# A change to a kernel

A Trainium2 kernel in raw Bass. Each change is traced through the code before it is run; then its result is given, and at the end why.

## The inputs

The reference program's inputs, by name, type and shape:

~~~text
x: float32 [4, 256, 256]
cond_2048: float32 [4, 256]
L0_cond_W_emb: float32 [256, 512]
L0_cond_b_emb: float32 [512]
L0_cond_g_norm: float32 [256]
L0_cond_W_qkv: float32 [256, 768]
L0_cond_g_q: float32 [16]
L0_cond_g_k: float32 [16]
L0_cond_W_out: float32 [256, 256]
L0_attn_W_qkv: float32 [256, 768]
L0_attn_W_out: float32 [256, 256]
L0_attn_b_out: float32 [256]
L0_ffn_w_gate: float32 [256, 1024]
L0_ffn_w_up: float32 [256, 1024]
L0_ffn_w_down: float32 [1024, 256]
L1_cond_W_ih: float32 [256, 768]
L1_cond_W_hh: float32 [256, 768]
L1_cond_b_ih: float32 [768]
L1_cond_b_hh: float32 [768]
L1_attn_w_qkv: float32 [256, 768]
L1_attn_w_o: float32 [256, 256]
L1_cond2_rms_weight: float32 [256]
L1_cond2_Wk: float32 [256, 256]
L1_cond2_Wo: float32 [256, 256]
L1_cond2_ln_gamma: float32 [256]
L1_cond2_ln_beta: float32 [256]
L1_ffn_Wr: float32 [256, 1]
L1_ffn_br: float32 [1]
L1_ffn_W1: float32 [256, 1024]
L1_ffn_b1: float32 [1024]
L1_ffn_W2: float32 [1024, 256]
L1_ffn_b2: float32 [256]
~~~

## The kernel

This version passes the check below. Parts that the changes do not touch are left out, as marked.

~~~python
from contextlib import ExitStack
import numpy as np
import concourse.bass as bass
from concourse import mybir
ALU = mybir.AluOpType
ACT = mybir.ActivationFunctionType
AX = mybir.AxisListType
F32 = mybir.dt.float32
BF16 = mybir.dt.bfloat16
I32 = mybir.dt.int32
RMAX = bass.bass_isa.ReduceOp.max
P = 128
B, S, D = 4, 256, 256
NH, HD = 16, 16
KC = D // P
ST = S // P
TOK = B * S
NT = TOK // P
FF = 1024
FC = FF // P
HC = NH * 32 // P
NBLK = 8
TOPK = S // 8
FP8_MAX = 448.0
EXP_BITS = 0x7F800000
C_ID = 0
C_TIE = C_ID + P
C_CAUS = C_TIE + ST * S
C_SLOT = C_CAUS + P
C_PART = C_SLOT + P
C_BASE = C_PART + KC
C_ROT = C_BASE + NT
C_ALL = C_ROT + ST * 2 * 2 * HD
# ... lines 34 to 53 left out
def build(nc, d, out):
    ctx = ExitStack()
    with ctx:
        def sb(name, shape, dt=F32):
            return ctx.enter_context(nc.sbuf_tensor(name, shape, dt))
        def psum(name, shape=(P, 512), dt=F32):
            return ctx.enter_context(nc.psum_tensor(name, list(shape), dt))
        def sem(name):
            return ctx.enter_context(nc.semaphore(name))
        cst = sb("cst", [P, C_ALL])
        w_emb = sb("w_emb", [P, KC, 2 * D])
        w_qkv1 = sb("w_qkv1", [P, KC, 3 * D])
        w_out1 = sb("w_out1", [P, KC, D])
        w_qkv2 = sb("w_qkv2", [P, KC, 3 * D])
# ... lines 68 to 79 stand in the diff
        g_norm = sb("g_norm", [P, KC])
        g_qk = sb("g_qk", [P, 2, HD])
        b_out2 = sb("b_out2", [P, KC])
        b_rz = sb("b_rz", [P, 2, 2 * D])
        b_n = sb("b_n", [P, KC])
        bhn = sb("bhn", [P, KC, 32])
        xT = sb("xT", [P, KC, TOK])
        big = sb("big", [P, NT, 3 * D])
        x_tok = big[:, :, 0:D]
        xr_tok = big[:, :, D:2 * D]
# ... lines 90 to 99 stand in the diff
            lhs = " ".join(names)
            return work[:, at:at + n].rearrange(f"p ({lhs}) -> p {lhs}", **dict(zip(names, shape)))
        aT = sb("aT", [P, KC, S])
        oT = sb("oT", [P, KC, S])
        yT = sb("yT", [P, KC, S])
# ... lines 105 to 110 left out
        qkp = sb("qkp", [P, ST, 2 * NH, 32])
# ... lines 112 to 114 left out
        probs_b = sb("probs_b", [P, 4, 512])
# ... lines 116 to 124 left out
        banks8 = psum("banks8", (P, 8 * 512))
        bank = [banks8[:, 512 * k:512 * (k + 1)] for k in range(8)]
        pS, pT, pO, pM = bank[0:2], bank[2:4], bank[4], bank[5:8]
        pSQ, pSK, pQR, pOV = pM, pS, pT[0], (pT[1], pO)
        ident = cst[:, C_ID:C_ID + P]
# ... lines 130 to 143 left out
        zero8 = sb("zero8", [P, ST, 4])
        nraw = sb("nraw", [P, ST, NH])
# ... lines 146 to 171 stand in the diff
        pre_n = sb("pre_n", [P, 16])
        zz = sb("zz", [P, 192])
        signs = sb("signs", [P, 2])
        nzh = sb("nzh", [P, 24])
        ld_x = sem("ld_x")
        ld_c = sem("ld_c")
        ld_w1 = sem("ld_w1")
        rd_pe, rd_act, rd_dve, rd_pool = sem("rd_pe"), sem("rd_act"), sem("rd_dve"), sem("rd_pool")
        dve_step, act_step, pool_step = sem("dve_step"), sem("act_step"), sem("pool_step")
# ... lines 181 to 187 left out
        s_o, s_ot, s_otc, s_proj, s_y, s_qkv2, s_qkv2c = (sem(n) for n in ("s_o", "s_ot", "s_otc", "s_proj", "s_y", "s_qkv2", "s_qkv2c"))
        s_out = sem("s_out")
        s_ptr, s_ptc, s_over = sem("s_ptr"), sem("s_ptc"), sem("s_over")
# ... lines 191 to 199 stand in the diff
        (f_wt, f_wtc, f_x3, f_x3c, f_keys, f_ks, f_kms, f_kr, f_score, f_srow, f_sh, f_aexp, f_att, f_attb, f_attd, f_proj, f_projc,
         f_yT, f_y, f_var, f_rs8, f_dg, f_lb, f_lx, f_sel, f_wrow, f_fx, f_fxc, f_selT, f_selTc, f_h1, f_wsh, f_wexp, f_tw, f_twc,
         f_gelu, f_ol, f_xw, f_sc, f_out) = (sem("f_" + n) for n in (
# ... lines 203 to 209 left out
        LD_F, LD_B = 11, 7
# ... lines 211 to 218 stand in the diff
        ks, kscr, xw = (work[:, 4096 + D * n:4096 + D * (n + 1)] for n in range(3))
        fxT = part(4096 + 3 * D, KC, P)
# ... lines 221 to 231 left out
        def next_round(eng, n):
            for s in (rd_pe, rd_act, rd_dve, rd_pool):
                eng.wait_ge(s, n)
        def end_round(eng, last, n, rd):
            eng.wait_ge(last, n)
            eng.sem_inc(rd, 1)
        def keep_warm(n, bank):
            for _ in range(n):
                nc.tensor.matmul(bank[:, :], zero16[:, 0:P], zero16[:, :], start=True, stop=True, skip_group_check=True)
        def attn_pe(pe, base, i, causal=False, form=None, LEAD=8, ahead=None):
            n0, g0 = (i + base) * NH, (i + base) * (NH // 4)
# ... lines 243 to 274 left out
            def rows(g):
                if form is None:
                    pe.wait_ge(s_max, n0 + (4 * g + 4))
                else:
                    pe.wait_ge(s_split, i * (NH // 4) + (g + 1))
                for t in range(ST):
                    mm = nc.tensor.transpose(view(pQR)[:, t * P:(t + 1) * P], qkp[:, t, 4 * g:4 * g + 4, :].rearrange("p h e -> p (h e)"),
                                             ident if form is None else ident16[:, :])
                mm.then_inc(s_qr, 1)
# ... lines 284 to 462 left out
        class Chain:
            def __init__(self, eng, s, n0=0):
                self.eng, self.s, self.n0, self.n = eng, s, n0, 0
            def done(self, ins):
                self.n += 1
                ins.then_inc(self.s, 1)
                self.eng.wait_ge(self.s, self.n0 + self.n)
# ... lines 470 to 514 left out
        def phase2_dve(v, n1):
# ... lines 516 to 541 left out
            with v.Fori(0, B) as i:
                N = 5
# ... lines 544 to 552 left out
                for c in range(KC):
                    ch.done(nc.vector.scalar_tensor_tensor(xT[:, c, bass.ds(i * S, S)], pT[1][:, c * S:(c + 1) * S], b_out2[:, c:c + 1],
                                                           xT[:, c, bass.ds(i * S, S)], ALU.add, ALU.add))
                v.sem_inc(rd_dve, 1)
# ... lines 557 to 686 stand in the diff
            return h_ring[:, h_at(t):h_at(t) + 24].rearrange("p (b x) -> p b x", b=B)[:, :, 3 * c + 2]
        def blocks(a, e, w=2):
# ... lines 689 to 709 stand in the diff
                    for j in range(4):
                        mm = nc.tensor.matmul(bank[32 * j:32 * j + B, 0:64], h_col(t, c),
# ... lines 712 to 775 stand in the diff
                nc.scalar.activation(gate_z[:, :], bank_z[:, 0:64], ACT.Sigmoid, scale=-1.0).then_inc(g_sz, 1)
                if t + 1 < S:
                    seed_r(t + 1)
                act.wait_ge(g_pn, t + 1)
# ... lines 780 to 818 stand in the diff
                nc.vector.memset(a[:, :], 0.0).then_inc(g_zero, 1)
            v.wait_ge(g_zero, 5)
            for n in range(2):
# ... lines 822 to 828 stand in the diff
            v.wait_ge(g_zero, 9)
            v.sem_inc(g_h, 1)
# ... lines 831 to 840 stand in the diff
                if t == 0:
                    v.wait_ge(g_nd, 1)
                nc.vector.transpose(blocks(npair[:, 16 * (t % RING):16 * (t % RING) + 128], 0), bank_n[:, 0:64].rearrange("p (m n) -> p m n", m=KC)).then_inc(g_tn, 1)
                v.wait_ge(g_sr, t + 1)
# ... lines 845 to 850 left out
                v.wait_ge(g_th, t + 1)
                v.wait_ge(g_tz, t + 1)
# ... lines 853 to 865 stand in the diff
                    pe.wait_ge(s_stage3, n)
                for o, w0, w1 in ((pM[t][:, :], 0, 2 * D), (pM[2][:, t * D:(t + 1) * D], 2 * D, 3 * D)):
# ... lines 868 to 885 left out
        def phase5_act(act):
            next_round(act, 14)
            with act.Fori(0, B) as i:
# ... lines 889 to 893 left out
                nc.scalar.copy(oT[:, :, :].rearrange("p a b -> p (a b)"), pT[0][:, :]).then_inc(s_otc, 1)
                end_round(act, s_otc, i + 9, rd_act)
# ... lines 896 to 907 stand in the diff
            heads = lambda a: a.rearrange("p (n h e) -> p n h e", n=2, e=HD)
            def rotate(ch, n, tiles):
                if 0 in tiles:
                    ch.done(nc.vector.memset(qkp[:, :, 0:NH, HD], 0.0))
                for t in tiles:
# ... lines 913 to 915 left out
                    src, a, b = heads(pM[t][:, :]), heads(tmp[:, t, :]), heads(sq[:, t, :])
# ... lines 917 to 924 left out
            with v.Fori(0, B) as i:
                N = 5
# ... lines 927 to 1137 left out
        def _(sp):
# ... lines 1139 to 1160 left out
            with nc.allow_non_contiguous_dma(reason="small vectors by partition"):
                sp.dma_start(b_n[:, :], cols(d["L1_cond_b_ih"][2 * D:3 * D])).then_inc(ld_b, 16)
                sp.dma_start(b1[:, :], cols(d["L1_ffn_b1"])).then_inc(ld_f, 16)
            for t, a in ((rmsw, d["L1_cond2_rms_weight"]), (qrow, d["cond_2048"][1, :]), (gamma, d["L1_cond2_ln_gamma"]),
                         (beta, d["L1_cond2_ln_beta"]), (wr, d["L1_ffn_Wr"].rearrange("a b -> (a b)")), (b2, d["L1_ffn_b2"]),
# ... lines 1166 to 1180 stand in the diff
                for b in range(B):
# ... lines 1182 to 1187 stand in the diff
            for n in range(4):
                sp.wait_ge(f_out, n + 1)
                sp.dma_start(o_d[:, 2 * n:2 * n + 2, :], lx[:, 2 * n:2 * n + 2, :]).then_inc(s_out, 16)
            sp.wait_ge(s_out, 16 * 4)
        @block.tensor
        def _(pe):
# ... lines 1194 to 1202 left out
            for n in range(8):
                src, c, hf = (x_tok, xr_tok)[n // 4], n // 2 % 2, n % 2
# ... lines 1205 to 1283 left out
        def _(pool):
# ... lines 1285 to 1287 left out
            nc.gpsimd.tensor_tensor(rstd[:, :], nrm[:, 0, 0:NT], half[:, 0:NT], ALU.pow).then_inc(s_rstd, 1)
# ... lines 1289 to 1294 stand in the diff
                nc.gpsimd.tensor_copy(aT[:, :, :], xnT[:, :, bass.ds(nxt * S, S)]).then_inc(s_stage, 1)
                end_round(pool, s_stage, i + 2, rd_pool)
            phase2_pool(pool)
        @block.vector
        def _(v):
# ... lines 1300 to 1352 left out
            chain.done(nc.vector.tensor_tensor(wt1[:, :, :], ix[:, :, :], x0[:, :, :], ALU.subtract))
            chain.done(nc.vector.tensor_scalar(wt0[:, :, :], wt1[:, :, :], -1.0, 1.0, ALU.mult, ALU.add))
# ... lines 1355 to 1360 stand in the diff
            with v.Fori(0, B) as i:
                N = 9
# ... lines 1363 to 1398 left out
~~~

## The check

Each version is built for the chip and then run in the instruction-level simulator with its race detector on. The run must end, and the outputs must be finite and agree with the reference within bounds. A version can fail by a data race, a semaphore race, a deadlock, NaN or inf, wrong values, a read of memory that it has not written, or a refusal by the build. The simulator fills memory that was never written with NaN and refuses most reads of bytes that still belong to an earlier tile. The race detector takes semaphore waits and drains, with what follows from them, as order. Queue order serves between TensorE's matmuls and transposes, except in the row-tile case below; on another engine it does not order a compute instruction's write after an earlier compute instruction's read, whatever the distance. It also counts as data races, when nothing orders them, two engines on one PSUM bank and 32-partition quadrant, reads included; two matmuls from different row tiles of one tiling mode into one bank and quadrant; and two Pool instructions in which different Q7 cores both read or both write the same 16 partitions, the cores being counted from each operand's start partition. A wait on an engine's compute instruction covers its earlier compute instructions. Most reads of SBUF or PSUM bytes last written under another tensor's name are refused, padding included.

## Change 1, to the kernel above

~~~diff
--- before.py
+++ after.py
@@ -68,12 +68,14 @@
         w_out2 = sb("w_out2", [P, KC, D])
         w_gate = sb("w_gate", [P, KC, FF])
         shared = sb("shared", [P, 4 * HC * S])
-        w_up = shared[:, 0:KC * FF].rearrange("p (c n) -> p c n", c=KC)
+        w_kt = shared[:, 0:KC * FF].rearrange("p (c n) -> p c n", c=KC)
         w_down = shared[:, KC * FF:].rearrange("p (c n) -> p c n", c=FC)
         kz = [shared[:, j * HC * S:(j + 1) * HC * S].rearrange("p (c n) -> p c n", c=HC) for j in range(4)]
         w_ih = sb("w_ih", [P, KC, 3 * D])
         w_hh = w_qkv2[:, :, :].rearrange("p k (g n) -> p k g n", g=3)
         w_qkv3 = w_qkv1
+        up_flat = w_qkv1[:, :, :].rearrange("p k n -> p (k n)")
+        w_up = [up_flat[:, 512 * n:512 * (n + 1)] for n in range(3)] + [w_out1[:, :, :].rearrange("p k n -> p (k n)")]
         w_out3 = sb("w_out3", [P, KC, D])
         condT = sb("condT", [P, KC, B])
         b_emb = sb("b_emb", [P, 4])
@@ -90,10 +92,15 @@
         big_flat = big[:, :, :].rearrange("p a b -> p (a b)")
         g_tok = [big_flat[:, 4096 + 512 * k:4608 + 512 * k] for k in range(2)]
         xnT = sb("xnT", [P, KC, TOK])
-        hist = xnT[:, :, :].rearrange("p c (b t) -> p (c b) t", b=B)
+        RING, TILE, TILES, G2_DMAS = 64, 32, S // 32, 16
+        xn_flat = xnT[:, :, :].rearrange("p c n -> p (c n)")
+        hist = xn_flat.rearrange("p (t c b u) -> p t c b u", t=TILES, c=KC, b=B)
+        xg = xn_flat.rearrange("p (t c n) -> p t c n", t=TILES, c=KC)
+        grids = sb("grids", [P, 4 * B * S])
+        grid, x0, wt0, wt1 = (grids[:, B * S * n:B * S * (n + 1)].rearrange("p (b s) -> p b s", b=B) for n in range(4))
         work = sb("work", [P, 6144])
         npair = work[:, 4096:5248]
-        g_row = [a.rearrange("p (u g n) -> p u g n", u=32, g=2) for a in (big_flat[:, 0:4096], work[:, 0:4096])]
+        g_row = [a.rearrange("p (u g n) -> p u g n", u=32, g=2) for a in (big_flat[:, 0:4096], grids[:, :])]
         def part(at, *shape):
             n = int(np.prod(shape))
             names = "abc"[:len(shape)]
@@ -146,26 +153,18 @@
         zero16 = sb("zero16", [P, 512], BF16)
         later16 = sb("later16", [P, P], BF16)
         rinv2 = sb("rinv2", [P, ST, NH])
-        grid = sb("grid", [P, B, S])
         ix = grid
-        x0 = sb("x0", [P, B, S])
-        wt0 = sb("wt0", [P, B, S])
-        wt1 = sb("wt1", [P, B, S])
         ix1 = grid
-        gmat = oT
-        gm1 = yT
-        sg = [part(512 * k, 512) for k in range(2)]
-        hid = part(1024, FF)
+        hid, sgm, kept = (work[:, FF * n:FF * (n + 1)] for n in range(3))
+        keptT = part(3 * FF, FC, P)
         win = sb("win", [P, FF // 4, 4], BF16)
         c1p = sb("c1p", [P, FF // 4, 5], BF16)
         c2p = sb("c2p", [P, FF // 4, 2], BF16)
         c3p = sb("c3p", [P, FF // 4, 1], BF16)
-        kept = [part(2048 + FF * k, FF) for k in range(2)]
-        keptT = part(4096, FC, S)
-        h_abs = probs_b[:, 0:2, :].rearrange("p a b -> p (a b)")
-        bias_rz = sb("bias_rz", [P, 2 * D])
-        RING, TILE, TILES = 64, 32, S // 32
+        bias_rz = b_rz[:, 0, :]
         h_ring = sb("h_ring", [P, 24 * (RING + 1)])
+        gmats = [a.rearrange("p (k s) -> p k s", k=KC) for a in (w_emb[:, 0, :], w_emb[:, 1, :], h_ring[:, 0:512], h_ring[:, 512:1024])]
+        gm1 = h_ring[:, 1024:1536].rearrange("p (k s) -> p k s", k=KC)
         gate_r = sb("gate_r", [P, 64])
         gate_z = sb("gate_z", [P, 64])
         zr = sb("zr", [P, 16])
@@ -191,9 +190,9 @@
         s_rinv, s_rinv2, s_split = sem("s_rinv"), sem("s_rinv2"), sem("s_split")
         ld_b, ld_ud, ld_w2 = sem("ld_b"), sem("ld_ud"), sem("ld_w2")
         s_am, s_gmax, s_v8 = sem("s_am"), sem("s_gmax"), sem("s_v8")
-        s_gm, s_xg, s_xgc, s_gu, s_silu, s_hm, s_hs, s_hst, s_hstc, s_down, s_x2 = (sem(n) for n in (
-            "s_gm", "s_xg", "s_xgc", "s_gu", "s_silu", "s_hm", "s_hs", "s_hst", "s_hstc", "s_down", "s_x2"))
-        ld_hh, ld_w3, ld_f, g_zero = sem("ld_hh"), sem("ld_w3"), sem("ld_f"), sem("g_zero")
+        (e_grid, e_gm, e_xg, e_xgc, e_gate, e_up, e_sig, e_gc, e_uc, e_hid, e_kept, e_tr, e_trc, e_dn, e_x2, p_step, gm_step) = (sem("e_" + n) for n in (
+            "grid gm xg xgc gate up sig gc uc hid kept tr trc dn x2 pstep gmstep").split())
+        ld_hh, ld_w3, ld_f, g_zero, g_zero5 = sem("ld_hh"), sem("ld_w3"), sem("ld_f"), sem("g_zero"), sem("g_zero5")
         s_stage3, s_qkv3 = sem("s_stage3"), sem("s_qkv3")
         g_h, g_hist, g_rm, g_nm, g_zm, g_tr, g_tn, g_tz, g_sr, g_sz, g_th, g_pn, g_zh, g_gi, g_ni, g_gd, g_nd, g_act, g_g2, g_sdr, g_sdn, g_sdz, g_open, g_row0 = (sem("g_" + n) for n in (
             "h hist rm nm zm tr tn tz sr sz th pn zh gi ni gd nd act g2 sdr sdn sdz open row0").split())
@@ -211,8 +210,8 @@
         wk = w_emb[:, 0, :].rearrange("p (c n) -> p c n", c=KC)
         wo = w_emb[:, 1, :].rearrange("p (c n) -> p c n", c=KC)
         w_1, w_2 = w_gate, w_down
-        wkT = w_up[:, 0, 0:2 * D].rearrange("p (c n) -> p c n", c=KC)
-        woT = w_up[:, 0, 2 * D:4 * D].rearrange("p (c n) -> p c n", c=KC)
+        wkT = w_kt[:, 0, 0:2 * D].rearrange("p (c n) -> p c n", c=KC)
+        woT = w_kt[:, 0, 2 * D:4 * D].rearrange("p (c n) -> p c n", c=KC)
         ycT = xnT
         x3, ln, lx = (big[:, :, n * D:(n + 1) * D] for n in range(3))
         dg, sel, selT, h1T = (part(1024 * n, NT, P) for n in range(4))
@@ -557,130 +556,8 @@
                 assert ch.n == N, ch.n
             n2 = chain.n0 + chain.n + B * N
             phase3_dve(v, n2)
-        def phase3_pe(pe):
-            def resample(n, b0):
-                pe.wait_ge(s_gm, n)
-                for m in range(KC):
-                    for k in range(KC):
-                        mm = nc.tensor.matmul(pT[1][:, m * S:(m + 1) * S], gmat[:, k, m * P:(m + 1) * P], xT[:, k, b0],
-                                              start=(k == 0), stop=(k == KC - 1), skip_group_check=True)
-                mm.then_inc(s_xg, 1)
-            next_round(pe, 9)
-            resample(1, slice(0, S))
-            pe.wait_ge(ld_ud, 16 * 2)
-            with pe.Fori(0, B) as i:
-                nxt = pe.snap(((i + 1) % B) * S)
-                pe.wait_ge(s_xgc, i + 1)
-                pe.wait_ge(rd_act, i + 9)
-                for t in range(ST):
-                    for n in range(2):
-                        u = 2 * t + n
-                        if u >= 2:
-                            pe.wait_ge(s_silu, i * 4 + (u - 1))
-                            pe.wait_ge(s_hm, i * 4 + (u - 1))
-                        for bank, w in ((pS[n], w_gate), (pT[n], w_up)):
-                            for k in range(KC):
-                                mm = nc.tensor.matmul(bank[:, :], aT[:, k, t * P:(t + 1) * P], w[:, k, n * 512:(n + 1) * 512],
-                                                      start=(k == 0), stop=(k == KC - 1))
-                        mm.then_inc(s_gu, 1)
-                def by_hidden(t):
-                    for c in range(FC):
-                        mm = nc.tensor.transpose(pM[1 + c // 4][:, (c % 4) * P:(c % 4 + 1) * P], kept[t][:, c * P:(c + 1) * P], ident)
-                    mm.then_inc(s_hst, 1)
-                def down(t):
-                    pe.wait_ge(s_hstc, i * 2 + (t + 1))
-                    for m in range(KC):
-                        for c in range(FC):
-                            mm = nc.tensor.matmul((pM[0], pO)[t][:, m * P:(m + 1) * P], w_down[:, c, m * P:(m + 1) * P],
-                                                  keptT[:, c, t * P:(t + 1) * P], start=(c == 0), stop=(c == FC - 1), skip_group_check=True)
-                    mm.then_inc(s_down, 1)
-                keep_warm(8, pM[1])
-                pe.wait_ge(s_hs, i * 2 + 1)
-                pe.wait_ge(s_hm, i * 4 + 4)
-                by_hidden(0)
-                resample(i + 2, bass.ds(nxt, S))
-                down(0)
-                pe.wait_ge(s_hs, i * 2 + 2)
-                by_hidden(1)
-                down(1)
-                end_round(pe, s_down, i * 2 + 2, rd_pe)
-            gru_pe(pe)
-        def phase3_act(act):
-            act.wait_ge(ld_b, 16 * LD_B)
-            next_round(act, 9)
-            with act.Fori(0, B) as i:
-                for u in range(4):
-                    act.wait_ge(s_gu, i * 4 + (u + 1))
-                    if u >= 2:
-                        act.wait_ge(s_hm, i * 4 + (u - 1))
-                    nc.scalar.activation(sg[u % 2], pS[u % 2][:, :], ACT.Silu).then_inc(s_silu, 1)
-                for t in range(ST):
-                    act.wait_ge(s_hst, i * 2 + (t + 1))
-                    for b in range(2):
-                        a = nc.scalar.copy(keptT[:, 4 * b:4 * b + 4, t * P:(t + 1) * P], pM[1 + b][:, :].rearrange("p (c s) -> p c s", c=4))
-                    a.then_inc(s_hstc, 1)
-                end_round(act, s_hstc, i * 2 + 2, rd_act)
-            gru_act(act)
-        def phase3_pool(pool):
-            with pool.Fori(0, B) as i:
-                next_round(pool, i + 9)
-                pool.sem_inc(rd_pool, 1)
-            gru_pool(pool)
-        def phase3_dve(v, n2):
-            chain = Chain(v, dve_step, n2)
-            v.wait_ge(ld_b, 16 * LD_B)
-            chain.done(nc.vector.tensor_tensor(bias_rz[:, :], b_rz[:, 0, :], b_rz[:, 1, :], ALU.add))
-            quad = lambda a: a.rearrange("p (g e) -> p g e", e=4)
-            def resampling(ch, b):
-                for k in range(KC):
-                    for dst, idx, w in ((gmat, x0, wt0), (gm1, ix1, wt1)):
-                        a = nc.vector.scalar_tensor_tensor(dst[:, k:k + 1, :], idx[:, b, :], cst[:, C_PART + k:C_PART + k + 1],
-                                                           w[:, b, :], ALU.is_equal, ALU.mult)
-                ch.done(a)
-                nc.vector.tensor_tensor(gmat[:, :, :], gmat[:, :, :], gm1[:, :, :], ALU.add).then_inc(s_gm, 1)
-            def resampled(n):
-                v.wait_ge(s_xg, n)
-                nc.vector.tensor_copy(aT[:, :, :].rearrange("p a b -> p (a b)"), pT[1][:, :]).then_inc(s_xgc, 1)
-            next_round(v, 9)
-            resampling(chain, slice(0, 1))
-            resampled(1)
-            with v.Fori(0, B) as i:
-                N = 11
-                ch = Chain(v, dve_step, i * N + chain.n0 + chain.n)
-                nxt = v.snap((i + 1) % B)
-                resampling(ch, bass.ds(nxt, 1))
-                for t in range(ST):
-                    for n in range(2):
-                        u = 2 * t + n
-                        v.wait_ge(s_silu, i * 4 + (u + 1))
-                        nc.vector.tensor_tensor(hid[:, n * 512:(n + 1) * 512], sg[n], pT[n][:, :], ALU.mult).then_inc(s_hm, 1)
-                    v.wait_ge(s_hm, i * 4 + (2 * t + 2))
-                    ab = h_abs
-                    ch.done(nc.vector.tensor_scalar(ab.bitcast(I32), hid.bitcast(I32), 0x7FFFFFFF, None, ALU.bitwise_and))
-                    a4, h4 = quad(ab), quad(hid)
-                    nc.vector.tensor_tensor(c1p[:, :, 1:4], a4[:, :, 0:3], a4[:, :, 1:4], ALU.is_ge)
-                    nc.vector.tensor_tensor(c2p[:, :, :], a4[:, :, 0:2], a4[:, :, 2:4], ALU.is_ge)
-                    ch.done(nc.vector.tensor_tensor(c3p[:, :, :], a4[:, :, 0:1], a4[:, :, 3:4], ALU.is_ge))
-                    ch.done(nc.vector.tensor_tensor(win[:, :, :], c1p[:, :, 1:5], c1p[:, :, 0:4], ALU.subtract))
-                    nc.vector.tensor_tensor(win[:, :, 0:2], win[:, :, 0:2], c2p[:, :, :], ALU.add)
-                    ch.done(nc.vector.tensor_tensor(win[:, :, 2:4], win[:, :, 2:4], c2p[:, :, :], ALU.subtract))
-                    nc.vector.tensor_tensor(win[:, :, 0:1], win[:, :, 0:1], c3p[:, :, :], ALU.add)
-                    ch.done(nc.vector.tensor_tensor(win[:, :, 3:4], win[:, :, 3:4], c3p[:, :, :], ALU.subtract))
-                    for e in range(4):
-                        a = nc.vector.scalar_tensor_tensor(quad(kept[t])[:, :, e:e + 1], win[:, :, e:e + 1], float(2 - e), h4[:, :, e:e + 1],
-                                                           ALU.is_ge, ALU.mult)
-                    a.then_inc(s_hs, 1)
-                    v.wait_ge(s_hs, i * 2 + (t + 1))
-                for t in range(ST):
-                    v.wait_ge(s_down, i * 2 + (t + 1))
-                    nc.vector.tensor_tensor(xT[:, :, bass.ds(i * S + t * P, P)], (pM[0], pO)[t][:, 0:2 * P].rearrange("p (c s) -> p c s", c=KC),
-                                            xT[:, :, bass.ds(i * S + t * P, P)], ALU.add).then_inc(s_x2, 1)
-                    if t == 0:
-                        resampled(i + 2)
-                end_round(v, s_x2, i * 2 + 2, rd_dve)
-                assert ch.n == N, ch.n
-            gru_dve(v, chain.n0 + chain.n + B * N)
-        bank_r, bank_n, bank_z, bank_g, bank_i = pS[0], pS[1], pT[0], pT[1], pO
+        bank_r, bank_n, bank_z = pS[0], pS[1], pT[0]
+        bank_a, bank_b, bank_c, bank_d, bank_e = pT[1], pO, pM[0], pM[1], pM[2]
         def h_at(t):
             return 24 * (0 if t == 0 else 1 + (t - 1) % RING)
         def h_col(t, c):
@@ -689,21 +566,64 @@
             return a.rearrange("p (r m x) -> p m r x", r=32, m=KC, x=w)[:, :, :, e]
         def every(a, e, w=2):
             return a.rearrange("p (x e) -> p x e", e=w)[:, :, e]
-        def gru_pe(pe):
+        def of_tile(a, tile):
+            return a.rearrange("p (b s) -> p b s", b=B)[:, :, tile * TILE:(tile + 1) * TILE]
+        def by_token(a):
+            return a.rearrange("p (b u) -> p b u", b=B)
+        def phase3_pe(pe):
+            def resample(b):
+                pe.wait_ge(e_gm, b + 1)
+                if b >= 2:
+                    pe.wait_ge(e_xgc, b - 1)
+                for m in range(KC):
+                    for k in range(KC):
+                        mm = nc.tensor.matmul((bank_c, bank_d)[b % 2][:, m * S:(m + 1) * S], gmats[b][:, k, m * P:(m + 1) * P], xT[:, k, b * S:(b + 1) * S],
+                                              start=(k == 0), stop=(k == KC - 1), skip_group_check=True)
+                mm.then_inc(e_xg, 1)
+            def hidden_in(tile, n, up, ks=range(KC)):
+                if 0 in ks:
+                    if tile and (n, up) == (0, 0):
+                        pe.wait_ge(e_trc, 2 * tile)
+                    if tile and (n, up) == (1, 0):
+                        pe.wait_ge(e_x2, 2 * tile)
+                    if tile and (n, up) == (1, 1):
+                        pe.wait_ge(g_nd, tile)
+                bank = ((bank_c, bank_d), (bank_e, bank_b))[n][up]
+                for k in ks:
+                    mm = nc.tensor.matmul(bank[:, :], xg[:, tile, k, :], w_gate[:, k, n * 512:(n + 1) * 512] if not up else w_up[2 * k + n],
+                                          start=(k == 0), stop=(k == KC - 1), skip_group_check=True)
+                    if k == KC - 1:
+                        mm.then_inc((e_gate, e_up)[up], 1)
+            def by_hidden(tile, n):
+                pe.wait_ge(e_kept, 2 * tile + n + 1)
+                for c in range(4):
+                    mm = nc.tensor.transpose((bank_c, bank_d)[n][:, c * P:(c + 1) * P], kept[:, 512 * n + c * P:512 * n + (c + 1) * P], ident)
+                mm.then_inc(e_tr, 1)
+            def down(tile, m, cs=range(FC)):
+                if 0 in cs:
+                    pe.wait_ge(e_trc, 2 * tile + 2)
+                    if m and tile:
+                        pe.wait_ge(g_gd, 4 * tile)
+                for c in cs:
+                    mm = nc.tensor.matmul((bank_e, bank_a)[m][:, 0:P], w_down[:, c, m * P:(m + 1) * P], keptT[:, c, :],
+                                          start=(c == 0), stop=(c == FC - 1), skip_group_check=True)
+                if FC - 1 in cs:
+                    mm.then_inc(e_dn, 1)
             def rows_in(tile, k):
+                if k == 0:
+                    pe.wait_ge(e_x2, 2 * tile + 2)
                 for b in range(B):
                     at = b * S + tile * TILE
-                    mm = nc.tensor.matmul(bank_g[32 * b:32 * b + 32, :], xT[:, k, at:at + TILE], w_ih[:, k, 0:2 * D],
+                    mm = nc.tensor.matmul(bank_a[32 * b:32 * b + 32, :], xT[:, k, at:at + TILE], w_ih[:, k, 0:2 * D],
                                           start=(k == 0), stop=(k == KC - 1), skip_group_check=True)
                 if k == KC - 1:
                     mm.then_inc(g_gi, 1)
-            def cols_in(tile, m):
-                for k in range(KC):
-                    mm = nc.tensor.matmul(bank_i[:, m * P:(m + 1) * P], w_ih[:, k, 2 * D + m * P:2 * D + (m + 1) * P],
-                                          xT[:, k, :].rearrange("p (b s) -> p b s", b=B)[:, :, tile * TILE:(tile + 1) * TILE],
-                                          start=(k == 0), stop=(k == KC - 1), skip_group_check=True)
-                if m == KC - 1:
-                    mm.then_inc(g_ni, 1)
+            def cols_in(tile):
+                for m in range(KC):
+                    for k in range(KC):
+                        mm = nc.tensor.matmul(bank_b[:, m * P:(m + 1) * P], w_ih[:, k, 2 * D + m * P:2 * D + (m + 1) * P], of_tile(xT[:, k, :], tile),
+                                              start=(k == 0), stop=(k == KC - 1), skip_group_check=True)
+                mm.then_inc(g_ni, 1)
             def gate(t, bank, g, seed, done):
                 pe.wait_ge(seed, t + 1)
                 for c in range(KC):
@@ -712,64 +632,116 @@
                                               w_hh[:, c, g, :].rearrange("p (m n) -> p m n", m=KC)[:, :, 32 * j:32 * j + 32],
                                               start=False, stop=(c == KC - 1), skip_group_check=True)
                 mm.then_inc(done, 1)
-            next_round(pe, 13)
+            next_round(pe, 9)
+            for b in range(B):
+                resample(b)
+            pe.wait_ge(ld_ud, 16 * 5)
+            pe.wait_ge(e_xgc, B)
+            for n in range(2):
+                for up in range(2):
+                    hidden_in(0, n, up)
             for bank in (bank_r, bank_n, bank_z):
                 mm = nc.tensor.matmul(bank[:, 0:64], zero16[:, 0:P], zero16[:, 0:64], start=True, stop=True, skip_group_check=True)
             mm.then_inc(g_open, 1)
-            pe.wait_ge(ld_hh, 16)
+            keep_warm(6, bank_a)
+            for n in range(2):
+                by_hidden(0, n)
+            for m in range(KC):
+                down(0, m)
             for k in range(KC):
                 rows_in(0, k)
-            for m in range(KC):
-                cols_in(0, m)
+            cols_in(0)
+            for n in range(2):
+                for up in range(2):
+                    hidden_in(1, n, up)
+            pe.wait_ge(ld_hh, 16)
             for t in range(S):
                 tile, u = divmod(t, TILE)
                 pe.wait_ge(g_h, t + 1)
                 gate(t, bank_r, 0, g_sdr, g_rm)
                 gate(t, bank_n, 2, g_sdn, g_nm)
                 gate(t, bank_z, 1, g_sdz, g_zm)
-                if tile + 1 < TILES and u in (2, 4):
-                    if u == 2 and tile:
-                        pe.wait_ge(g_gd, 4 * tile + 4)
-                    rows_in(tile + 1, u // 2 - 1)
-                elif tile + 1 < TILES and u in (6, 8):
-                    if u == 6:
-                        pe.wait_ge(g_nd, tile + 1)
-                    cols_in(tile + 1, u // 2 - 3)
-                else:
-                    keep_warm(1, pM[2])
-            end_round(pe, g_zm, S, rd_pe)
+                if u in (8, 9) and tile + 1 < TILES:
+                    by_hidden(tile + 1, u - 8)
+                elif u in (11, 12, 13, 14) and tile + 1 < TILES:
+                    down(tile + 1, (u - 11) // 2, range(4 * ((u - 11) % 2), 4 * ((u - 11) % 2) + 4))
+                elif u in (16, 17) and tile + 1 < TILES:
+                    rows_in(tile + 1, u - 16)
+                elif u == 18 and tile + 1 < TILES:
+                    cols_in(tile + 1)
+                elif u in range(19, 27) and tile + 2 < TILES:
+                    hidden_in(tile + 2, (u - 19) // 4, (u - 19) // 2 % 2, [(u - 19) % 2])
+                elif u < 8 or u >= 28 or tile + 1 == TILES:
+                    keep_warm(1, bank_a)
+            pe.wait_ge(g_zm, S)
+            pe.sem_inc(rd_pe, 5)
             phase5_pe(pe)
-        def gru_act(act):
+        def phase3_act(act):
+            def regather(b):
+                act.wait_ge(e_xg, b + 1)
+                return nc.scalar.copy(xg[:, :, :, TILE * b:TILE * (b + 1)].rearrange("p t m u -> p m t u"),
+                                      (bank_c, bank_d)[b % 2][:, :].rearrange("p (m t u) -> p m t u", m=KC, t=TILES)).then_inc(e_xgc, 1)
+            def gate_sigmoid(tile, n):
+                act.wait_ge(e_gate, 2 * tile + n + 1)
+                if tile:
+                    act.wait_ge(e_kept, 2 * tile - 1 + n)
+                nc.scalar.activation(sgm[:, 512 * n:512 * (n + 1)], (bank_c, bank_e)[n][:, :], ACT.Sigmoid).then_inc(e_sig, 1)
+            def gate_copy(tile, n):
+                nc.scalar.copy(hid[:, 512 * n:512 * (n + 1)], (bank_c, bank_e)[n][:, :]).then_inc(e_gc, 1)
+            def up_copy(tile, n):
+                act.wait_ge(e_up, 2 * tile + n + 1)
+                if tile:
+                    act.wait_ge(e_tr, 2 * tile - 1 + n)
+                nc.scalar.copy(kept[:, 512 * n:512 * (n + 1)], (bank_d, bank_b)[n][:, :]).then_inc(e_uc, 1)
+            def by_hidden_out(tile, n):
+                act.wait_ge(e_tr, 2 * tile + n + 1)
+                if tile:
+                    act.wait_ge(e_dn, 2 * tile)
+                nc.scalar.copy(keptT[:, 4 * n:4 * n + 4, :].rearrange("p c s -> p (c s)"), (bank_c, bank_d)[n][:, :]).then_inc(e_trc, 1)
             def cols_out(tile, m):
+                if m == 0:
+                    act.wait_ge(g_ni, tile + 1)
                 dst = npair[:, 16 * TILE * (tile % 2):16 * TILE * (tile % 2 + 1)].rearrange("p (u b x) -> p b u x", b=B, x=4)[:, :, :, 2 * m + 1]
-                return nc.scalar.activation(dst, bank_i[:, m * P:(m + 1) * P].rearrange("p (b u) -> p b u", b=B),
-                                            ACT.Identity, bias=b_n[:, m:m + 1])
-            def seed(t, bank, rows, done):
+                a = nc.scalar.activation(dst, by_token(bank_b[:, m * P:(m + 1) * P]), ACT.Identity, bias=b_n[:, m:m + 1])
+                if m == KC - 1:
+                    a.then_inc(g_nd, 1)
+            def seed(bank, rows, done):
                 return nc.scalar.copy(bank[:, 0:64], rows).then_inc(done, 1)
             def seed_r(t):
                 if t % TILE == 0:
-                    act.wait_ge(g_g2, 256 * (t // TILE + 1))
-                seed(t, bank_r, g_row[t // TILE % 2][:, t % TILE, 0, :], g_sdr)
+                    act.wait_ge(g_g2, G2_DMAS * 16 * (t // TILE + 1))
+                seed(bank_r, g_row[t // TILE % 2][:, t % TILE, 0, :], g_sdr)
             def seed_nz(t):
-                seed(t, bank_n, bhn[:, :, :].rearrange("p m n -> p (m n)"), g_sdn)
+                seed(bank_n, bhn[:, :, :].rearrange("p m n -> p (m n)"), g_sdn)
                 if t:
                     act.wait_ge(g_sz, t)
-                seed(t, bank_z, g_row[t // TILE % 2][:, t % TILE, 1, :], g_sdz)
-            next_round(act, 13)
+                seed(bank_z, g_row[t // TILE % 2][:, t % TILE, 1, :], g_sdz)
+            act.wait_ge(ld_b, 16 * LD_B)
+            next_round(act, 9)
+            for b in range(B):
+                regather(b)
+            for n in range(2):
+                gate_sigmoid(0, n)
+                gate_copy(0, n)
+                up_copy(0, n)
+            for n in range(2):
+                by_hidden_out(0, n)
+            for m in range(KC):
+                cols_out(0, m)
+            for n in range(2):
+                gate_sigmoid(1, n)
+                gate_copy(1, n)
+                up_copy(1, n)
             act.wait_ge(g_zero, 9)
-            nc.scalar.activation(every(zr[:, :], 1), every(zr[:, :], 0), ACT.Sigmoid).then_inc(g_act, 1)
-            act.wait_ge(g_act, 1)
-            act.wait_ge(g_ni, 1)
-            for m in range(KC):
-                a = cols_out(0, m)
-            a.then_inc(g_nd, 1)
             act.wait_ge(g_open, 1)
             seed_r(0)
             seed_nz(0)
+            act.sem_inc(g_act, 1)
             for t in range(S):
                 tile, u = divmod(t, TILE)
                 act.wait_ge(g_tr, t + 1)
-                nc.scalar.activation(zr[:, :].rearrange("p (b c e) -> p c b e", b=B, c=KC)[:, :, :, 1], gate_r[:, :].rearrange("p (c x) -> p c x", c=KC)[:, :, 0:B], ACT.Sigmoid).then_inc(g_sr, 1)
+                nc.scalar.activation(zr[:, :].rearrange("p (b c e) -> p c b e", b=B, c=KC)[:, :, :, 1],
+                                     gate_r[:, :].rearrange("p (c x) -> p c x", c=KC)[:, :, 0:B], ACT.Sigmoid).then_inc(g_sr, 1)
                 act.wait_ge(g_zm, t + 1)
                 if t:
                     act.wait_ge(g_tz, t)
@@ -780,39 +752,110 @@
                 nc.scalar.activation(every(nzh[:, :], 0, 3), every(pre_n[:, :], 1), ACT.Tanh, scale=-1.0).then_inc(g_th, 1)
                 if t + 1 < S:
                     seed_nz(t + 1)
-                if tile + 1 < TILES and u in (12, 14):
-                    if u == 12:
-                        act.wait_ge(g_ni, tile + 2)
-                    a = cols_out(tile + 1, u // 2 - 6)
-                    if u == 14:
-                        a.then_inc(g_nd, 1)
-            end_round(act, g_th, S, rd_act)
+                if u in (9, 10) and tile + 1 < TILES:
+                    by_hidden_out(tile + 1, u - 9)
+                elif u in (19, 20) and tile + 1 < TILES:
+                    cols_out(tile + 1, u - 19)
+                elif u in (21, 25) and tile + 2 < TILES:
+                    gate_sigmoid(tile + 2, (u - 21) // 4)
+                elif u in (22, 26) and tile + 2 < TILES:
+                    gate_copy(tile + 2, (u - 22) // 4)
+                elif u in (23, 27) and tile + 2 < TILES:
+                    up_copy(tile + 2, (u - 23) // 4)
+            act.wait_ge(g_th, S)
+            act.sem_inc(rd_act, 5)
             phase5_act(act)
-        def gru_pool(pool):
-            next_round(pool, 13)
-            nc.gpsimd.memset(shared[:, :], 0.0).then_inc(g_hist, 1)
-            nc.gpsimd.memset(qkp[:, :, :, :], 0.0).then_inc(g_hist, 1)
-            pool.wait_ge(g_hist, 2)
-            nc.gpsimd.memset(qkp[:, :, NH:2 * NH, HD], 1.0).then_inc(g_hist, 1)
-            pool.wait_ge(g_hist, 3)
-            for tile in range(TILES):
-                pool.wait_ge(g_h, TILE * (tile + 1) + 1)
-                at = h_at(TILE * tile + 1)
-                src = h_ring[:, at:at + 24 * TILE].rearrange("p (u b c e) -> p c b u e", b=B, c=KC, e=3)[:, :, :, :, 2]
-                for c in range(KC):
-                    a = nc.gpsimd.tensor_copy(hist[:, B * c:B * (c + 1), TILE * tile:TILE * (tile + 1)], src[:, c])
-                a.then_inc(g_hist, 1)
-            end_round(pool, g_hist, 3 + TILES, rd_pool)
+        quad = lambda a: a.rearrange("p (g e) -> p g e", e=4)
+        def multiplied(eng, op, chain, tile, n):
+            h, s, k = (a[:, 512 * n:512 * (n + 1)] for a in (hid, sgm, kept))
+            eng.wait_ge(e_gc, 2 * tile + n + 1)
+            chain.done(op.tensor_tensor(h, h, s, ALU.mult))
+            eng.wait_ge(e_uc, 2 * tile + n + 1)
+            op.tensor_tensor(h, h, k, ALU.mult).then_inc(e_hid, 1)
+        def pruned(eng, chain, tile, n):
+            op = nc.vector
+            h, ab, k = (a[:, 512 * n:512 * (n + 1)] for a in (hid, sgm, kept))
+            one, two, three, w = (a[:, P * n:P * (n + 1), :] for a in (c1p, c2p, c3p, win))
+            eng.wait_ge(e_hid, 2 * tile + n + 1)
+            chain.done(op.tensor_scalar(ab.bitcast(I32), h.bitcast(I32), 0x7FFFFFFF, None, ALU.bitwise_and))
+            a4, h4 = quad(ab), quad(h)
+            op.tensor_tensor(one[:, :, 1:4], a4[:, :, 0:3], a4[:, :, 1:4], ALU.is_ge)
+            op.tensor_tensor(two, a4[:, :, 0:2], a4[:, :, 2:4], ALU.is_ge)
+            chain.done(op.tensor_tensor(three, a4[:, :, 0:1], a4[:, :, 3:4], ALU.is_ge))
+            chain.done(op.tensor_tensor(w, one[:, :, 1:5], one[:, :, 0:4], ALU.subtract))
+            op.tensor_tensor(w[:, :, 0:2], w[:, :, 0:2], two, ALU.add)
+            chain.done(op.tensor_tensor(w[:, :, 2:4], w[:, :, 2:4], two, ALU.subtract))
+            op.tensor_tensor(w[:, :, 0:1], w[:, :, 0:1], three, ALU.add)
+            chain.done(op.tensor_tensor(w[:, :, 3:4], w[:, :, 3:4], three, ALU.subtract))
+            for e in range(4):
+                a = op.scalar_tensor_tensor(quad(k)[:, :, e:e + 1], w[:, :, e:e + 1], float(2 - e), h4[:, :, e:e + 1], ALU.is_ge, ALU.mult)
+            a.then_inc(e_kept, 1)
+        def pruned_pool(pool, chain, tile, n):
+            op = nc.gpsimd
+            h, ab, k = (a[:, 512 * n:512 * (n + 1)] for a in (hid, sgm, kept))
+            h4, a4, k4 = quad(h), quad(ab), quad(k)
+            one, two, three, w = (a[:, P * n:P * (n + 1), :] for a in (c1p, c2p, c3p, win))
+            pool.wait_ge(e_hid, 2 * tile + n + 1)
+            chain.done(op.tensor_scalar(ab, h, 0.0, 2.0, ALU.is_ge, ALU.mult))
+            chain.done(op.tensor_tensor(ab, ab, h, ALU.mult))
+            chain.done(op.tensor_tensor(ab, ab, h, ALU.subtract))
+            for dst, lo, hi in ((one[:, :, 1:4], a4[:, :, 0:3], a4[:, :, 1:4]), (two, a4[:, :, 0:2], a4[:, :, 2:4]), (three, a4[:, :, 0:1], a4[:, :, 3:4])):
+                e = dst.shape[2]
+                chain.done(op.tensor_tensor(k4[:, :, 0:e], lo, hi, ALU.subtract))
+                chain.done(op.tensor_scalar(dst, k4[:, :, 0:e], 0.0, None, ALU.is_ge))
+            chain.done(op.tensor_tensor(w, one[:, :, 1:5], one[:, :, 0:4], ALU.subtract))
+            op.tensor_tensor(w[:, :, 0:2], w[:, :, 0:2], two, ALU.add)
+            chain.done(op.tensor_tensor(w[:, :, 2:4], w[:, :, 2:4], two, ALU.subtract))
+            op.tensor_tensor(w[:, :, 0:1], w[:, :, 0:1], three, ALU.add)
+            chain.done(op.tensor_tensor(w[:, :, 3:4], w[:, :, 3:4], three, ALU.subtract))
+            for e in range(4):
+                a = op.tensor_scalar(k4[:, :, e:e + 1], w[:, :, e:e + 1], float(2 - e), None, ALU.is_ge)
+            chain.done(a)
+            op.tensor_tensor(k, k, h, ALU.mult).then_inc(e_kept, 1)
+        def phase3_pool(pool):
+            chain = Chain(pool, p_step)
+            pool.wait_ge(e_kept, 2)
+            for tile in range(-1, TILES):
+                if tile + 2 < TILES:
+                    for n in range(2):
+                        multiplied(pool, nc.gpsimd, chain, tile + 2, n)
+                        pruned_pool(pool, chain, tile + 2, n)
+                if tile == TILES - 1:
+                    pool.wait_ge(e_dn, 2 * TILES)
+                    nc.gpsimd.memset(shared[:, :], 0.0).then_inc(g_zero5, 1)
+                    nc.gpsimd.memset(qkp[:, :, :, :], 0.0).then_inc(g_zero5, 1)
+                    pool.wait_ge(g_zero5, 2)
+                    nc.gpsimd.memset(qkp[:, :, NH:2 * NH, HD], 1.0).then_inc(g_zero5, 1)
+                    pool.wait_ge(g_zero5, 3)
+                if tile >= 0:
+                    pool.wait_ge(g_h, TILE * (tile + 1) + 1)
+                    at = h_at(TILE * tile + 1)
+                    src = h_ring[:, at:at + 24 * TILE].rearrange("p (u b c e) -> p c b u e", b=B, c=KC, e=3)[:, :, :, :, 2]
+                    for c in range(KC):
+                        a = nc.gpsimd.tensor_copy(hist[:, tile, c, :, :], src[:, c])
+                    a.then_inc(g_hist, 1)
+            pool.wait_ge(g_hist, TILES)
+            pool.sem_inc(rd_pool, 5)
             phase5_pool(pool)
-        def gru_dve(v, n3):
+        def phase3_dve(v, n2):
+            chain = Chain(v, dve_step, n2)
+            def grown(tile, m):
+                v.wait_ge(e_dn, 2 * tile + m + 1)
+                nc.vector.tensor_tensor(of_tile(xT[:, m, :], tile), by_token((bank_e, bank_a)[m][:, 0:P]),
+                                        of_tile(xT[:, m, :], tile), ALU.add).then_inc(e_x2, 1)
             def rows_out(tile, n):
-                return nc.vector.tensor_tensor(g_tok[tile % 2][:, P * n:P * (n + 1)], bank_g[:, P * n:P * (n + 1)],
+                if n == 0:
+                    v.wait_ge(g_gi, tile + 1)
+                return nc.vector.tensor_tensor(g_tok[tile % 2][:, P * n:P * (n + 1)], bank_a[:, P * n:P * (n + 1)],
                                                bias_rz[:, P * n:P * (n + 1)], ALU.add).then_inc(g_gd, 1)
             def keep_h(t):
                 h = every(h_ring[:, h_at(t):h_at(t) + 24], 2, 3)
                 return nc.vector.tensor_tensor(nzh[:, :].rearrange("p (x e) -> p x e", e=3)[:, :, 1:3], h.unsqueeze(2).broadcast_to([P, 8, 2]),
                                                signs[:, :].unsqueeze(1).broadcast_to([P, 8, 2]), ALU.mult).then_inc(g_zh, 1)
-            next_round(v, 13)
+            v.wait_ge(ld_b, 16 * LD_B)
+            next_round(v, 9)
+            chain.done(nc.vector.tensor_tensor(bias_rz, b_rz[:, 0, :], b_rz[:, 1, :], ALU.add))
+            v.wait_ge(e_xg, B)
             for a in g_row:
                 nc.vector.memset(a[:, :, :, :], 0.0).then_inc(g_row0, 1)
             for a in (h_ring, gate_r, zr, pre_n, zz):
@@ -822,7 +865,11 @@
                 nc.vector.memset(signs[:, n:n + 1], 1.0 - 2 * n).then_inc(g_zero, 1)
             nc.vector.memset(every(zz[:, :], 1, 3), 1.0).then_inc(g_zero, 1)
             nc.vector.tensor_copy(h_ring[:, 0:24].rearrange("p (b c e) -> p c b e", b=B, c=KC)[:, :, :, 2], condT[:, :, :]).then_inc(g_zero, 1)
-            v.wait_ge(g_gi, 1)
+            for n in range(2):
+                multiplied(v, nc.vector, chain, 0, n)
+                pruned(v, chain, 0, n)
+            for m in range(KC):
+                grown(0, m)
             for n in range(4):
                 rows_out(0, n)
             v.wait_ge(g_act, 1)
@@ -831,10 +878,10 @@
             keep_h(0)
             for t in range(S):
                 tile, u = divmod(t, TILE)
-                if tile + 1 < TILES and u in (8, 10, 12, 14):
-                    if u == 8:
-                        v.wait_ge(g_gi, tile + 2)
-                    rows_out(tile + 1, u // 2 - 4)
+                if u in (13, 15) and tile + 1 < TILES:
+                    grown(tile + 1, (u - 13) // 2)
+                elif u in (18, 19, 20, 21) and tile + 1 < TILES:
+                    rows_out(tile + 1, u - 18)
                 v.wait_ge(g_rm, t + 1)
                 nc.vector.transpose(gate_r[:, :], bank_r[:, 0:64]).then_inc(g_tr, 1)
                 v.wait_ge(g_nm, t + 1)
@@ -853,13 +900,14 @@
                 if t == 0:
                     v.wait_ge(g_zh, 1)
                 if u == 0 and tile >= 2:
-                    v.wait_ge(g_hist, 3 + tile - 1)
+                    v.wait_ge(g_hist, tile - 1)
                 nc.vector.tensor_tensor_scan(h_ring[:, h_at(t + 1):h_at(t + 1) + 24], zz[:, 0:24], nzh[:, :], 0.0, ALU.mult, ALU.subtract).then_inc(g_h, 1)
                 if t + 1 < S:
                     v.wait_ge(g_h, t + 2)
                     keep_h(t + 1)
-            end_round(v, g_h, S + 1, rd_dve)
-            phase5_dve(v, n3)
+            v.wait_ge(g_h, S + 1)
+            v.sem_inc(rd_dve, 5)
+            phase5_dve(v, chain.n0 + chain.n)
         def phase5_pe(pe):
             def project(n, t):
                 if t == 0:
@@ -896,12 +944,15 @@
             phase6_act(act)
         def phase5_pool(pool):
             next_round(pool, 14)
-            by_batch = hist[:, :, :].rearrange("p (c b) t -> p c b t", c=KC)
-            nc.gpsimd.tensor_copy(aT[:, :, :].unsqueeze(2), by_batch[:, :, 0:1, :]).then_inc(s_stage3, 1)
+            def staged(b):
+                for c in range(KC):
+                    a = nc.gpsimd.tensor_copy(aT[:, c, :].rearrange("p (t o u) -> p t o u", t=TILES, o=1), hist[:, :, c, b, :])
+                a.then_inc(s_stage3, 1)
+            staged(slice(0, 1))
             with pool.Fori(0, B) as i:
                 nxt = pool.snap((i + 1) % B)
                 pool.wait_ge(s_qkv3, i * 2 + 2)
-                nc.gpsimd.tensor_copy(aT[:, :, :].unsqueeze(2), by_batch[:, :, bass.ds(nxt, 1), :]).then_inc(s_stage3, 1)
+                staged(bass.ds(nxt, 1))
                 end_round(pool, s_stage3, i + 2, rd_pool)
             phase6_pool(pool)
         def phase5_dve(v, n3):
@@ -1166,15 +1217,14 @@
                          (brc[:, :], d["L1_ffn_br"])):
                 sp.dma_start(t, a.partition_broadcast(P)).then_inc(ld_f, 16)
             next_round(sp, 5)
+            sp.dma_start(w_down, rows(d["L0_ffn_w_down"])).then_inc(ld_ud, 16)
+            for k in range(KC):
+                for n in range(2):
+                    sp.dma_start(w_up[2 * k + n], d["L0_ffn_w_up"][k * P:(k + 1) * P, n * 512:(n + 1) * 512]).then_inc(ld_ud, 16)
             sp.dma_start(w_hh[:, :, :, :].rearrange("p k g n -> p k (g n)"), rows(d["L1_cond_W_hh"])).then_inc(ld_hh, 16)
-            sp.dma_start(w_qkv3[:, :, :], rows(d["L1_attn_w_qkv"])).then_inc(ld_w3, 16)
+            sp.wait_ge(e_xg, B)
             sp.dma_start(wk, rows(d["L1_cond2_Wk"])).then_inc(ld_f, 16)
             sp.dma_start(wo, rows(d["L1_cond2_Wo"])).then_inc(ld_f, 16)
-            next_round(sp, 9)
-            sp.dma_start(w_up, rows(d["L0_ffn_w_up"])).then_inc(ld_ud, 16)
-            sp.dma_start(w_down, rows(d["L0_ffn_w_down"])).then_inc(ld_ud, 16)
-            next_round(sp, 13)
-            sp.dma_start(w_1[:, :, :], rows(d["L1_ffn_W1"])).then_inc(ld_f, 16)
             sp.wait_ge(g_row0, 2)
             for tile in range(TILES):
                 sp.wait_ge(g_gd, 4 * tile + 4)
@@ -1182,6 +1232,10 @@
                     for j in range(4):
                         sp.dma_start(g_row[tile % 2][32 * j + b:32 * j + b + 1, :, :, :].rearrange("p u g (m n) -> p u (g m) n", m=KC),
                                      g_tok[tile % 2][32 * b:32 * b + 32, :].rearrange("u (g n) -> u g n", g=4)[:, :, 32 * j:32 * j + 32]).then_inc(g_g2, 16)
+            sp.wait_ge(e_gate, 2 * TILES)
+            sp.wait_ge(e_up, 2 * TILES)
+            sp.dma_start(w_1[:, :, :], rows(d["L1_ffn_W1"])).then_inc(ld_f, 16)
+            sp.dma_start(w_qkv3[:, :, :], rows(d["L1_attn_w_qkv"])).then_inc(ld_w3, 16)
             next_round(sp, 18)
             sp.dma_start(w_2[:, :, :], rows(d["L1_ffn_W2"])).then_inc(ld_w2, 16)
             o_d = out.rearrange("b (t p) d -> p (b t) d", p=P)
@@ -1289,6 +1343,18 @@
             nc.gpsimd.memset(amax[:, :, :], 0.0).then_inc(rd_pool, 1)
             next_round(pool, 1)
             nc.gpsimd.tensor_copy(aT[:, :, :], xnT[:, :, 0:S]).then_inc(s_stage, 1)
+            pool.wait_ge(e_grid, 1)
+            ch = Chain(pool, gm_step)
+            for b in range(B):
+                for dst, idx, w in ((gmats[b], x0, wt0), (gm1, ix1, wt1)):
+                    for k in range(KC):
+                        a = nc.gpsimd.tensor_scalar(dst[:, k, :], idx[:, b, :], cst[:, C_PART + k:C_PART + k + 1], None, ALU.is_equal)
+                    ch.done(a)
+                    for k in range(KC):
+                        a = nc.gpsimd.tensor_tensor(dst[:, k, :], dst[:, k, :], w[:, b, :], ALU.mult)
+                    ch.done(a)
+                nc.gpsimd.tensor_tensor(gmats[b], gmats[b], gm1, ALU.add).then_inc(e_gm, 1)
+                pool.wait_ge(e_gm, b + 1)
             with pool.Fori(0, B) as i:
                 nxt = pool.snap((i + 1) % B)
                 pool.wait_ge(s_qkv, i * 2 + 2)
@@ -1355,6 +1421,7 @@
             chain.done(nc.vector.tensor_scalar(ix1[:, :, :], x0[:, :, :], 1.0, 0.0, ALU.add, ALU.max))
             chain.done(nc.vector.tensor_scalar(ix1[:, :, :], ix1[:, :, :], float(D - 1), None, ALU.min))
             chain.done(nc.vector.tensor_scalar(x0[:, :, :], x0[:, :, :], 0.0, float(D - 1), ALU.max, ALU.min))
+            v.sem_inc(e_grid, 1)
             next_round(v, 1)
             mean_squares(chain, 1)
             normalise(chain, 1)
~~~

### Trace

1. The diff in order.
- Weights: `w_up` moves to `w_qkv1` (three 512-column slices) and `w_out1`. `w_kt` takes shared[0:2048], and `w_down` stays at shared[2048:4096].
- Layout: `hist` and `xg` are tile-major views of `xnT`. `grids` replaces four tensors and is also `g_row[1]`. `hid`, `sgm`, `kept`, `keptT` lie in work[0:4096]. `gmats` and `gm1` lie in `w_emb` and `h_ring`. `bias_rz` is `b_rz[:, 0, :]`.
- Semaphores: the `e_*` family, `p_step`, `gm_step` and `g_zero5` come in; the `s_gm` family goes.
- Phase 3 and the GRU merge: FFN tiles of 4×32 tokens run between GRU steps, in banks a=pT[1], b=pO, c, d, e=pM[0..2].
- Pool prunes tiles 1 to 7. The SP load order changes, phase 5 staging changes, Pool builds `gmats` early, and DVE signals `e_grid`.

2. Sizes. `w_qkv1` holds 2·768 = 1536 = 3·512, and `w_out1` holds 512. `w_up[2 * k + n]` runs 0..3 on both the DMA and matmul sides. `grids` is 4096, which 32·2·64 needs. `hid`, `sgm`, `kept` end at 3072 and `keptT` at 4096, where `npair` starts. `h_ring` has 24·65 = 1560 columns and `gm1` ends at 1536. SBUF use does not grow.

3. Early matrices. Pool waits `e_grid`, which DVE raises after its chained last write of `x0`. Each pass closes on `ch.done`, and the add closes on `pool.wait_ge(e_gm, b + 1)` before `gm1` is rewritten. Are `w_emb` bytes still in use then? Pool is past `next_round(pool, 1)`; the embedding lines are left out. Later overwrites are ordered: DVE's memset of `h_ring` and `grids` follows `v.wait_ge(e_xg, B)`, and SP's `wk`, `wo` loads follow the same wait. The fourth `e_xg` needs `e_gm` at 4, after every read of `grids`.

4. SP loads after round 5. `ld_ud` gets one `w_down` and four `w_up` DMAs, 80 = 16·5, the value PE waits for. `w_qkv1` already took a load at this point. Does phase 2 still use the upper half of `shared` as `kz`, or `w_out1`? Those attention lines are left out, so neither can be settled. Nothing printed shows such a use. At the other end, `w_1` and `w_qkv3` wait for `e_gate` and `e_up` at 16, which is 8 tiles × 2.

5. Resampling. resample(2) rewrites bank c after `e_xgc` ≥ 1, resample(3) rewrites d after ≥ 2, and hidden_in(0) starts after `e_xgc` ≥ 4. `regather` puts batch b at columns 32b of every tile, so `xg[:, tile, k, :]` is 128 tokens ordered (b, u). `of_tile` uses the same order in `grown`. Values line up.

6. Tile 0. ACT reads c (sigmoid, copy) and d (up) for n=0, then e and b for n=1. DVE waits `e_gc` 1, multiplies by `sgm`, waits `e_uc` 1, multiplies by `kept`, then prunes. by_hidden(0,0) writes c after `e_kept` 1 and by_hidden(0,1) writes d after `e_kept` 2; both imply the ACT reads finished. down(0,0) writes e after `e_trc` 2, later on ACT than the reads of e. cols_in(0) writes b after `e_x2` 2, which lies behind `e_kept` 2. hidden_in(1) waits `e_trc` 2 for c and d, `e_x2` 2 for e, `g_nd` 1 for b. Each bank has its wait.

7. First keep_warm in the GRU, t=0, writes bank a. DVE's `rows_out(0, n)` reads a, and `v.sem_inc(g_h, 1)` is a sequencer instruction, which the PSUM page of the Trainium skill says is no completion signal. Is the read ordered? PE also waits `g_sdr` 1; ACT's seed waits `g_g2` 256; those 16 DMAs follow `sp.wait_ge(g_gd, 4)`, raised by the four reads themselves. Closed.

8. Middle trip, tile=1 (preparing tile 2 and input of tile 3).
- PE u=8,9: by_hidden(2) waits `e_kept` 5 and 6. ACT u=9,10 copies out. PE u=11 waits `e_trc` 6.
- down m=1 at u=13 waits `g_gd` 8, rows_out(0) and (1) done. DVE `grown` at u=13 needs `e_dn` 5 (PE u=12), at u=15 needs 6 (PE u=14).
- rows_in at u=16 waits `e_x2` 6. rows_out at u=18 waits `g_gi` 3, raised at u=17. cols_in at u=18; ACT u=19 waits `g_ni` 3.
- hidden_in(3): c at u=19,20; d at 21,22; e at 23,24; b at 25,26 after `g_nd` 3, raised at ACT u=20. ACT reads at 21/22, 23, 25/26, 27, each after its PE step.
- keep_warm at u≥28 follows `g_h` t+1, a DVE completion behind the u=21 reads.
No wait points forward, and no bank has two unordered engines.

9. Buffer reuse. `gate_sigmoid` waits `e_kept` 2·tile−1+n, the last read of `hid` and `sgm` in the previous tile. `up_copy` waits `e_tr`, the last read of `kept`; `by_hidden_out` waits `e_dn` for `keptT`. Correct at tile 1: `e_kept` 1 and 2, from DVE.

10. Pool arithmetic. h≥0 gives 2h−h = h and h<0 gives 0−h, so |h|. Comparisons go through `k4` scratch, whose earlier content was already consumed before `e_hid`, and every dependent pair has `chain.done` between it. The two unchained adds touch disjoint columns and the chained one behind covers them. All operands are SBUF, starting at partition 0. Do DVE and Pool increments of `e_hid` and `e_kept` mix? Pool starts after `pool.wait_ge(e_kept, 2)`, DVE's last pruning increment; closed. That wait also puts Pool behind DVE's `next_round(v, 9)`.

11. Pool progress. Trip −1 prunes tile 1. Trip 0 needs `e_uc` 6 (ACT t=27), then `g_h` 33. Trip 1 needs ACT t=59, then `g_h` 65. DVE at t=64 waits `g_hist` 1, and at t=96 waits 2; both come earlier. On trip 7 the memset of `shared` waits `e_dn` 16. `hist` tile k overwrites `xg` tile k only after `g_h` 32(k+1)+1, behind PE's hidden_in(k). No cycle.

12. Rounds and chains. Each engine adds 5, taking 9 to 14, which `next_round(…, 14)` expects. `phase5_dve` gets `chain.n0 + chain.n`, counting every done of the straight-line code. PE's wait on `g_zm` S does not cover the last keep_warm into pT[1]. The printed phase 5 uses start with PE projections, and a reader of a PE result is behind that matmul; the rest is left out.

13. SP rows. `g_row[0]` is rewritten for tile 2 after `g_gd` 12, at t=53, when tile 0's seeds are long read. `g_g2` at 256 per tile cannot be filled by the next tile's DMAs, issued only after `g_gd` rises inside the current tile.

14. Phase 5 staging. `hist[:, :, c, b, :]` gives [P, 8, 1, 32], matching the view of `aT`; one increment per call, on the second copy, keeps `s_stage3` at i+2. Closed.

15. Weighing. No printed line shows a fault. The riskiest new accesses are the early `w_down` and `w_out1` loads, whose old readers are left out; `next_round(sp, 5)` is the line ordering them after phase 1. The riskiest visible one is keep_warm on bank a, closed by `g_g2` behind `g_gd`. The forecast is a pass, with some doubt for the unseen phase 2 readers.

Verdict before the run: it passes the check (chance of passing: 75 in 100).

### Result

The version passed the check. It also gave the right result on a Trainium2 chip.

## Why change 1 passed

A near version failed with a data race:

~~~text
PsumBankConflict: PSUM bank conflict (core 0): DVE READ(banks8) and the earlier PE WRITE(banks8) both use PSUM bank 7, partitions 0-31, and nothing orders them: the earlier instruction is PE instruction #1541 and engine DVE is only synchronized with PE instructions through #1533.
Prior Instruction I-993 :  PE Matmult out=[dt.float32@banks8_set+3712:[[4096, 128], [1, 128]]] in=[dt.float32@work_set+3968:[[6144, 128], [1, 128]], dt.float32@shared_set+3968:[[4096, 128], [1, 128]]] start_tensor_calc=False stop_tensor_calc=True tile_size=(128, 128) tile_position=(0, 0)  update:S[e_dn]++1
[cut]
~~~

From that version to this one:

~~~diff
--- before.py
+++ after.py
@@ -603,6 +603,8 @@
                 if 0 in cs:
                     pe.wait_ge(e_trc, 2 * tile + 2)
+                    if m and tile:
+                        pe.wait_ge(g_gd, 4 * tile)
                 for c in cs:
-                    mm = nc.tensor.matmul(bank_e[:, m * P:(m + 1) * P], w_down[:, c, m * P:(m + 1) * P], keptT[:, c, :],
+                    mm = nc.tensor.matmul((bank_e, bank_a)[m][:, 0:P], w_down[:, c, m * P:(m + 1) * P], keptT[:, c, :],
                                           start=(c == 0), stop=(c == FC - 1), skip_group_check=True)
                 if FC - 1 in cs:
@@ -611,6 +613,4 @@
                 if k == 0:
                     pe.wait_ge(e_x2, 2 * tile + 2)
-                    if tile:
-                        pe.wait_ge(g_gd, 4 * tile)
                 for b in range(B):
                     at = b * S + tile * TILE
@@ -672,5 +672,5 @@
                 elif u in range(19, 27) and tile + 2 < TILES:
                     hidden_in(tile + 2, (u - 19) // 4, (u - 19) // 2 % 2, [(u - 19) % 2])
-                else:
+                elif u < 8 or u >= 28 or tile + 1 == TILES:
                     keep_warm(1, bank_a)
             pe.wait_ge(g_zm, S)
@@ -842,5 +842,5 @@
             def grown(tile, m):
                 v.wait_ge(e_dn, 2 * tile + m + 1)
-                nc.vector.tensor_tensor(of_tile(xT[:, m, :], tile), by_token(bank_e[:, m * P:(m + 1) * P]),
+                nc.vector.tensor_tensor(of_tile(xT[:, m, :], tile), by_token((bank_e, bank_a)[m][:, 0:P]),
                                         of_tile(xT[:, m, :], tile), ALU.add).then_inc(e_x2, 1)
             def rows_out(tile, n):
~~~

The easiest break is the down projection's PSUM output. `grown(tile, 0)` starts on `v.wait_ge(e_dn, 2 * tile + m + 1)`, while PE may already be in the m=1 chain. In the near version both halves lay in `bank_e`.

The message fits. Offset 3712 = 7·512 + 128, so bank 7, m=1. Operands `work_set+3968` (3072 + 7·128) and `shared_set+3968` (2048 + 7·256 + 128) mark c=7. DVE is synchronized through #1533, eight matmuls before #1541, so with m=0. The DVE read is likely `grown(tile, 0)`; the tile is not named.

The rule, in the check and the Trainium skill's PSUM page, is that two engines may not share a bank and quadrant unordered, even at disjoint columns. `(bank_e, bank_a)[m][:, 0:P]` gives m=1 another bank.

Bank a then needs three orders. `pe.wait_ge(g_gd, 4 * tile)` puts the previous tile's `rows_out` before down m=1. `pe.wait_ge(e_x2, 2 * tile + 2)` puts `grown` before `rows_in`. `elif u < 8 or u >= 28 or tile + 1 == TILES` drops `keep_warm` at u=15, which nothing would order with `grown(tile + 1, 1)` (not run).

The trace in hindsight. The forecast was right. One sentence of step 10 is false as written: the two unchained adds both write column 0 (`w[:, :, 0:2]` and `w[:, :, 0:1]`). Each is disjoint only from the chained subtract behind it, and the first of those subtracts' `chain.done` orders the two adds, so the conclusion stands. Steps 6 to 8 carry it: the waits they give, such as `g_gd` 8, `e_dn` 5 and 6, `e_x2` 6 and `g_gi` 3, recount correctly. The real risk is only partly closed. Step 8 never says that m=0 and m=1 land in different banks, nor that u=15 has no `keep_warm`, though it concludes "no bank has two unordered engines", which is true. Step 15 names another `keep_warm` risk.

Steps 3, 4 and 12 rested in part on left-out lines. The pass settles, for the simulated run, the early `w_emb`, `w_down` and `w_out1` writes and the last `keep_warm` before phase 5. On the chip, only the right result is known.

To carry over. When matmul output chunks are read by another engine chunk by chunk, check that the next chunk goes to another PSUM bank or 32-partition quadrant, or waits for the read; then recheck every other writer and reader of that bank and quadrant, warm-up matmuls included.
